# A change to a kernel

A Trainium2 kernel in raw Bass. Each change is traced through the code before it is run; then its result is given, and at the end why.

## The inputs

From the reference program:

~~~python
kernel_name = 'mk_dlrm_tower_d1_rec_r8_c9d72b'
~~~

The reference program's inputs, by name, type and shape:

~~~text
dense_ctx: float32 [1024, 16]
ids: int32 [1024, 39]
tbl_0: float32 [1000, 16]
tbl_1: float32 [1000, 16]
tbl_2: float32 [1250, 16]
tbl_3: float32 [125000, 16]
tbl_4: float32 [12500, 16]
tbl_5: float32 [1000, 16]
tbl_6: float32 [12500, 16]
tbl_7: float32 [1250, 16]
tbl_8: float32 [1000, 16]
tbl_9: float32 [1250, 16]
tbl_10: float32 [1250, 16]
tbl_11: float32 [1000, 16]
tbl_12: float32 [1000, 16]
tbl_13: float32 [125000, 16]
tbl_14: float32 [1000, 16]
tbl_15: float32 [1250, 16]
tbl_16: float32 [125000, 16]
tbl_17: float32 [1000, 16]
tbl_18: float32 [1250, 16]
tbl_19: float32 [125000, 16]
tbl_20: float32 [1000, 16]
tbl_21: float32 [12500, 16]
tbl_22: float32 [1000, 16]
tbl_23: float32 [1250, 16]
tbl_24: float32 [1250, 16]
tbl_25: float32 [12500, 16]
tbl_26: float32 [1250, 16]
tbl_27: float32 [125000, 16]
tbl_28: float32 [125000, 16]
tbl_29: float32 [125000, 16]
tbl_30: float32 [12500, 16]
tbl_31: float32 [1250, 16]
tbl_32: float32 [125000, 16]
tbl_33: float32 [125000, 16]
tbl_34: float32 [1000, 16]
tbl_35: float32 [1000, 16]
tbl_36: float32 [125000, 16]
tbl_37: float32 [1250, 16]
tbl_38: float32 [12500, 16]
W_top1: float32 [272, 512]
b_top1: float32 [512]
W_top2: float32 [512, 256]
b_top2: float32 [256]
W_top3: float32 [256, 1]
L0_rec_w0: float32 [1521, 128]
L0_rec_b0: float32 [128]
L0_rec_w1: float32 [4992, 128]
L0_rec_b1: float32 [128]
L0_rec_w2: float32 [4992, 128]
L0_rec_b2: float32 [128]
~~~

## The kernel

This version passes the check below.

~~~python
from contextlib import ExitStack
import numpy as np
import concourse.bass as bass
from concourse import mybir
ALU = mybir.AluOpType
ACT = mybir.ActivationFunctionType
F32 = mybir.dt.float32
F32R = mybir.dt.float32r
I32 = mybir.dt.int32
P = 128
F = 39
D = 16
S = 128
BATCH = 1024
POINTS = BATCH * D
BLOCK_SAMPLES = P // D
QBLOCKS = 4
QPOINTS = QBLOCKS * P
QUADS = POINTS // QPOINTS
QSAMPLES = QBLOCKS * BLOCK_SAMPLES
SEGQ = 8
SEGMENTS = QUADS // SEGQ
SEGB = SEGQ * QSAMPLES
DISTS = F // 2 + 1
DT = 3
TILES = -(-DISTS // DT)
ROWS = DT * F
LAST_ROWS = (DISTS - (TILES - 1) * DT) * F
GROUPS = 10
GW = 4 * S
FX = F + 1
RING = 5
PARTS = P // F
LROWS = PARTS * F
LOOKUPS = -(-QSAMPLES // PARTS)
H1, H2 = 512, 256
ACT_GROUPS = (0, 2, 4, 5, 7, 9)
DVE_GROUPS = {1: 0, 3: 2, 6: 5, 8: 7}
SLOT = {0: 0, 4: 1, 2: 2, 5: 3, 7: 4, 9: 5}
NA, ND, SLOTS = len(ACT_GROUPS), len(DVE_GROUPS), len(SLOT)
STORED = 16 * 2 * PARTS
CHAIN = 4
LOOKS = (range(0), range(0, 2), range(2, 8), range(8, LOOKUPS))
EARLY = 5
XD_AHEAD = QBLOCKS
def bass_dlrm_cin_tower(nc, t):
    with ExitStack() as ctx:
        def sb(name, shape, dt=F32):
            return ctx.enter_context(nc.sbuf_tensor(name, shape, dt))
        def psum(name, shape):
            return ctx.enter_context(nc.psum_tensor(name, shape, F32))
        def sem(name):
            return ctx.enter_context(nc.semaphore(name))
        ident = sb("ident", [P, P])
        mask = sb("mask", [P, BLOCK_SAMPLES])
        idx = sb("idx", [LROWS, QUADS * LOOKUPS], I32)
        idx_raw = sb("idx_raw", [LROWS, QUADS * LOOKUPS], I32)
        idx_now = sb("idx_now", [LROWS, LOOKUPS], I32)
        base = sb("base", [LROWS, 1])
        looked = sb("looked", [LROWS, LOOKUPS, D])
        fields = sb("fields", [ROWS, QPOINTS])
        pairs = sb("pairs", [P, TILES, QPOINTS])
        w0 = sb("w0", [ROWS, TILES, S])
        w0t = sb("w0t", [ROWS, TILES, S])
        w1h = sb("w1h", [P, F * S], F32R)
        w1l = sb("w1l", [P, F * S], F32R)
        w2 = sb("w2", [P, F, S])
        b0 = sb("b0", [P, 1])
        b2 = sb("b2", [P, 1])
        b2x = sb("b2x", [P, 1])
        x = sb("x", [P, QBLOCKS, FX])
        v32 = sb("v32", [P, QPOINTS])
        vh = sb("vh", [P, QPOINTS], F32R)
        vl = sb("vl", [P, QPOINTS], F32R)
        m = sb("m", [P, 2, SLOTS, GW])
        r = sb("r", [P, 2, SLOTS // 2, GW])
        y = sb("y", [P, 2, S])
        xd = sb("xd", [P, XD_AHEAD, FX, BLOCK_SAMPLES])
        g = sb("g", [P, FX, SEGB])
        z1 = sb("z1", [P, BATCH])
        z2 = sb("z2", [P, BATCH])
        bt1 = sb("bt1", [P, H1 // P])
        bt2 = sb("bt2", [P, H2 // P])
        wt3 = sb("wt3", [P, H2 // P])
        w1raw = g[:].rearrange("p i b -> p (i b)")[:, 0:F * S]
        idx_f = r[0:LROWS, 0, 0, 0:QUADS * LOOKUPS]
        wt1 = pairs[:, 0:2, :]
        wt2 = pairs[:, 2:4, :].rearrange("p a (c n) -> p (a c) n", n=H2)
        wt1d = pairs[0:D, 4, :]
        dense = pairs[0:D, 5:7, :]
        hidden = m[:].rearrange("p a c n -> p (a c) n")
        h1 = hidden[:, 0:8, :].rearrange("p (a f) n -> p a f n", a=2)
        h2 = hidden[:, 8:12, :].rearrange("p (a f) n -> p a f n", a=2)
        out_row = r[0:1, 0, 0:2, :]
        pt = psum("pt", [P, RING, GW])
        pv = psum("pv", [P, QPOINTS])
        pg = psum("pg", [P, GW])
        px = psum("px", [P, GW])
        pxt = px[:, 0:QBLOCKS * F].rearrange("p (c i) -> p c i", i=F)
        pz = px[:, SEGB:2 * SEGB]
        idx_in = sem("idx_in")
        consts_in = sem("consts_in")
        w0_in = sem("w0_in")
        w1_in = sem("w1_in")
        w2_in = sem("w2_in")
        mlp_in = sem("mlp_in")
        prep = sem("prep")
        idx_ready = sem("idx_ready")
        w0_ready = sem("w0_ready")
        w1h_ready = sem("w1h_ready")
        w1l_ready = sem("w1l_ready")
        b2_ready = sem("b2_ready")
        idx_staged = sem("idx_staged")
        looked_up = sem("looked_up")
        xt_stored = sem("xt_stored")
        fields_in = sem("fields_in")
        pairs_in = [sem(f"pairs_in{i}") for i in range(TILES)]
        pairs_ready = sem("pairs_ready")
        pairs_used = sem("pairs_used")
        xt_turned = sem("xt_turned")
        x_one = sem("x_one")
        x_ready = sem("x_ready")
        vh_ready = sem("vh_ready")
        v32_ready = sem("v32_ready")
        vl_ready = sem("vl_ready")
        t_ready = sem("t_ready")
        act_scaled = sem("act_scaled")
        dve_scaled = sem("dve_scaled")
        pool_added = sem("pool_added")
        chain = sem("chain")
        xd_ready = sem("xd_ready")
        g_made = sem("g_made")
        g_kept = sem("g_kept")
        l2_done = sem("l2_done")
        z_kept = sem("z_kept")
        z1_kept = sem("z1_kept")
        h_made = sem("h_made")
        h_kept = sem("h_kept")
        out_done = sem("out_done")
        xt_dram = t["xt"]
        block = ctx.enter_context(nc.Block())
        @block.sync
        def _(sp):
            sp.dma_start(idx_raw[:], t["ids"]).then_inc(idx_in, 16)
            sp.dma_start(base[:], t["base"]).then_inc(idx_in, 16)
            sp.dma_start(w0[:], t["w0"]).then_inc(w0_in, 16)
            sp.dma_start(w0t[:], t["w0t"]).then_inc(w0_in, 16)
            sp.dma_start(ident[:], t["ident"]).then_inc(consts_in, 16)
            sp.dma_start(mask[:], t["mask"]).then_inc(consts_in, 16)
            sp.dma_start(b0[:], t["b0"]).then_inc(consts_in, 16)
            sp.dma_start(b2[:], t["b2"]).then_inc(consts_in, 16)
            sp.dma_start(w1raw.rearrange("p (i s) -> p i s", s=S), t["w1"].rearrange("(i j) s -> j i s", j=S)).then_inc(w1_in, 16)
            for half in range(2):
                sp.dma_start(m[:, half, SLOT[GROUPS - 1], 3 * S:4 * S], t["b1"].partition_broadcast(P)).then_inc(consts_in, 16)
            def store(q):
                sp.wait_ge(looked_up, (q + 1) * (16 * LOOKUPS))
                for part in range(PARTS):
                    n = min(LOOKUPS, QSAMPLES - part * LOOKUPS)
                    src = looked[part * F:(part + 1) * F, 0:n, :].rearrange("f c d -> f (c d)")
                    for copy in range(2):
                        dst = xt_dram[copy * F:(copy + 1) * F, bass.ds(q * QPOINTS + part * (LOOKUPS * D), n * D)]
                        sp.dma_start(dst, src).then_inc(xt_stored, 16)
            def rows_of(q, first, step, n):
                return bass.AP(tensor=xt_dram.tensor, offset=q * QPOINTS + first * POINTS,
                               ap=[[step * POINTS, n], [POINTS, F], [1, QPOINTS]])
            def load(q):
                sp.wait_ge(xt_stored, (q + 1) * STORED)
                sp.wait_ge(pairs_ready, q * TILES + 1)
                sp.wait_ge(xt_turned, q + 1)
                sp.dma_start(fields[:], rows_of(q, 0, 0, DT)).then_inc(fields_in, 16)
                for tile in range(TILES):
                    sp.wait_ge(pairs_used, q * TILES + tile + 1)
                    n = DT if tile < TILES - 1 else LAST_ROWS // F
                    sp.dma_start(pairs[0:n * F, tile, :], rows_of(q, tile * DT, 1, n)).then_inc(pairs_in[tile], 16)
            store(0)
            load(0)
            store(1)
            sp.dma_start(w2[:], t["w2"].rearrange("(i j) s -> j i s", j=S)).then_inc(w2_in, 16)
            sp.dma_start(bt1[:], t["bt1"]).then_inc(mlp_in, 16)
            sp.dma_start(bt2[:], t["bt2"]).then_inc(mlp_in, 16)
            sp.dma_start(wt3[:], t["wt3"]).then_inc(mlp_in, 16)
            with sp.Fori(1, QUADS - 1) as q:
                load(q)
                store(q + 1)
            load(QUADS - 1)
            sp.wait_ge(pairs_used, (QUADS + 1) * TILES)
            sp.dma_start(wt1, t["wt1"].rearrange("(c p) n -> p c n", p=P)).then_inc(mlp_in, 16)
            sp.dma_start(wt1d, t["wt1d"]).then_inc(mlp_in, 16)
            sp.dma_start(dense.rearrange("p a n -> p (a n)"), t["dense"]).then_inc(mlp_in, 16)
            sp.dma_start(wt2, t["wt2"].rearrange("(c p) n -> p c n", p=P)).then_inc(mlp_in, 16)
            sp.wait_ge(h_kept, 2 * (H1 + H2) // P + 2)
            sp.dma_start(t["out"], out_row.rearrange("p a n -> p (a n)")).then_inc(out_done, 16)
            sp.wait_ge(out_done, 16)
        @block.gpsimd
        def _(pool):
            pool.sem_inc(pool_added, 4)
            pool.wait_ge(idx_ready, 1)
            def stage(q, first=False):
                if not first:
                    pool.wait_ge(xt_stored, q * STORED)
                nc.gpsimd.tensor_copy(idx_now[:], idx[:, bass.ds(q * LOOKUPS, LOOKUPS)]).then_inc(idx_staged, 1)
            def lookups(which):
                for n in which:
                    nc.gpsimd.indirect_dma_start(
                        out=looked[:, n, :], out_offset=None, in_=t["tables"],
                        in_offset=bass.IndirectOffsetOnAxis(ap=idx_now[:, n:n + 1], axis=0),
                    ).then_inc(looked_up, 16)
            def diagonal(q, c):
                b = q * QBLOCKS + c
                pool.wait_ge(x_ready, q * 2 + (3 if c < 3 else 4))
                pool.wait_ge(g_made, b + 1)
                nc.gpsimd.tensor_tensor(
                    xd[:, c, :, :], x[:, c, :].unsqueeze(2).to_broadcast([P, FX, BLOCK_SAMPLES]),
                    mask[:].unsqueeze(1).to_broadcast([P, FX, BLOCK_SAMPLES]), ALU.mult).then_inc(xd_ready, 1)
            def add(q, c):
                par, b = c % 2, q * QBLOCKS + c
                pool.wait_ge(act_scaled, b * NA + NA + 4)
                pool.wait_ge(dve_scaled, b * ND + ND + 3)
                pool.wait_ge(chain, b * CHAIN + 2)
                nc.gpsimd.tensor_tensor(r[:, par, 0:2, :], m[:, par, 0:2, :], m[:, par, 2:4, :], ALU.add).then_inc(pool_added, 1)
                pool.wait_ge(pool_added, b * 2 + 5)
                nc.gpsimd.tensor_tensor(r[:, par, 0, :], r[:, par, 0, :], r[:, par, 1, :], ALU.add).then_inc(pool_added, 1)
            for q in range(3):
                stage(q, first=(q == 0))
                pool.wait_ge(idx_staged, q + 1)
                lookups(range(LOOKUPS))
            pool.wait_ge(consts_in, 96)
            pool.wait_ge(x_one, 1)
            def quad(q, look):
                for c in range(QBLOCKS):
                    diagonal(q, c)
                    if look and c == 1:
                        pool.wait_ge(idx_staged, q + 4)
                    add(q, c)
                    if look and c == 0:
                        stage(q + 3)
                    if look:
                        lookups(LOOKS[c])
            with pool.Fori(0, QUADS - 3) as q:
                quad(q, True)
            with pool.Fori(QUADS - 3, QUADS) as q:
                quad(q, False)
        @block.tensor
        def _(pe):
            pe.sem_inc(g_made, XD_AHEAD)
            pe.sem_inc(pairs_used, TILES)
            pe.sem_inc(xt_turned, 1)
            def layer0(q, between=None):
                pe.wait_ge(fields_in, (q + 1) * 16)
                pe.wait_ge(x_ready, q * 2 + 2)
                for c in range(QBLOCKS):
                    n = ROWS if c == 0 else F
                    mm = pe.transpose(px[:, c * F:c * F + n], fields[0:n, c * P:(c + 1) * P], ident[0:n, 0:n])
                mm.then_inc(xt_turned, 1)
                pe.wait_ge(v32_ready, q * 2 + 2)
                pe.wait_ge(vh_ready, q * 2 + 2)
                for tile in range(TILES):
                    if tile == 3 and between:
                        between()
                    rows = ROWS if tile < TILES - 1 else LAST_ROWS
                    pe.wait_ge(pairs_ready, q * TILES + tile + 2)
                    mm = pe.matmul(pv[:, :], w0[0:rows, tile, :], pairs[0:rows, tile, :],
                                   start=(tile == 0), stop=(tile == TILES - 1))
                    mm.then_inc(pairs_used, 1)
            def layer1(q, c, between=None):
                b = q * QBLOCKS + c
                pe.wait_ge(vh_ready, q * 2 + (3 if c < 3 else 4))
                pe.wait_ge(vl_ready, q * 2 + (1 if c < 3 else 2))
                pts = slice(c * P, (c + 1) * P)
                for n in range(GROUPS):
                    if n == RING and between:
                        between()
                    last = (n + RING) % GROUPS
                    before = b if n >= RING else b - 1
                    if last in ACT_GROUPS:
                        pe.wait_ge(act_scaled, before * NA + NA + ACT_GROUPS.index(last) + 1)
                    else:
                        pe.wait_ge(dve_scaled, before * ND + ND + list(DVE_GROUPS).index(last) + 1)
                    cols = slice(n * GW, min((n + 1) * GW, F * S))
                    w = cols.stop - cols.start
                    out = pt[:, n % RING, 0:w]
                    pe.matmul(out, vh[:, pts], w1h[:, cols], start=True, stop=False)
                    pe.matmul(out, vh[:, pts], w1l[:, cols], start=False, stop=False)
                    pe.matmul(out, vl[:, pts], w1h[:, cols], start=False, stop=True).then_inc(t_ready, 1)
            def gram(q, c):
                par, b = c % 2, q * QBLOCKS + c
                pe.wait_ge(chain, b * CHAIN + 3 * CHAIN)
                pe.wait_ge(xd_ready, b + 1)
                pe.wait_ge(g_kept, b + 1)
                pe.matmul(pg[:, 0:FX * BLOCK_SAMPLES], y[:, par, :],
                          xd[:, c, :, :].rearrange("p i b -> p (i b)"), start=True, stop=True).then_inc(g_made, 1)
            def layer2(seg, more):
                pe.wait_ge(w2_in, 16)
                pe.wait_ge(g_kept, (seg + 1) * (SEGQ * QBLOCKS) + 1)
                pe.wait_ge(z_kept, seg + 1)
                if more:
                    pe.wait_ge(x_ready, (seg + 1) * (SEGQ * 2) + 4)
                for i in range(F):
                    mm = pe.matmul(pz, w2[:, i, :], g[:, i, :], start=(i == 0), stop=(i == F - 1))
                mm.then_inc(l2_done, 1)
            def hidden1(half):
                cols = slice(half * 512, (half + 1) * 512)
                for f in range(H1 // P):
                    out = pt[:, f, :]
                    fs = slice(f * P, (f + 1) * P)
                    if half:
                        pe.wait_ge(h_kept, f + 1)
                    pe.matmul(out, wt1[:, 0, fs], z1[:, cols], start=True, stop=False)
                    pe.matmul(out, wt1[:, 1, fs], z2[:, cols], start=False, stop=False)
                    pe.matmul(out, wt1d[:, fs], dense[:, half, :], start=False, stop=True).then_inc(h_made, 1)
            def quad(q, more):
                layer1(q, 2, lambda: gram(q, 0))
                if more:
                    layer0(q + 1, lambda: gram(q, 1))
                    layer1(q, 3, lambda: gram(q, 2))
                    layer1(q + 1, 0)
                    layer1(q + 1, 1, lambda: gram(q, 3))
                else:
                    layer1(q, 3, lambda: gram(q, 1))
                    gram(q, 2)
                    pe.wait_ge(mlp_in, 7 * 16)
                    pe.wait_ge(z_kept, SEGMENTS)
                    pe.wait_ge(z1_kept, SEGMENTS - 1)
                    pe.wait_ge(act_scaled, (QUADS * QBLOCKS + 1) * NA)
                    pe.wait_ge(dve_scaled, (QUADS * QBLOCKS + 1) * ND)
                    hidden1(0)
                    gram(q, 3)
            pe.wait_ge(consts_in, 96)
            pe.wait_ge(w0_ready, 1)
            layer0(0)
            pe.wait_ge(w1h_ready, 1)
            pe.wait_ge(w1l_ready, 1)
            layer1(0, 0)
            layer1(0, 1)
            with pe.Fori(0, SEGMENTS - 1) as seg:
                with pe.Fori(0, SEGQ) as k:
                    quad(seg * SEGQ + k, True)
                layer2(seg, True)
            with pe.Fori(QUADS - SEGQ, QUADS - 1) as q:
                quad(q, True)
            quad(QUADS - 1, False)
            layer2(SEGMENTS - 1, False)
            pe.wait_ge(z_kept, SEGMENTS + 1)
            pe.wait_ge(z1_kept, SEGMENTS)
            hidden1(1)
            kept = 2 * H1 // P
            for half in range(2):
                for f in range(H2 // P):
                    pe.wait_ge(h_kept, kept)
                    out = pt[:, 2 * half + f, :]
                    for c in range(H1 // P):
                        mm = pe.matmul(out, wt2[:, c, f * P:(f + 1) * P], h1[:, half, c, :],
                                       start=(c == 0), stop=(c == H1 // P - 1))
                    mm.then_inc(h_made, 1)
            kept += 2 * H2 // P
            for half in range(2):
                pe.wait_ge(h_kept, kept)
                out = (pv if half else pg)[0:1, :]
                for c in range(H2 // P):
                    mm = pe.matmul(out, wt3[:, c:c + 1], h2[:, half, c, :], start=(c == 0), stop=(c == H2 // P - 1))
                mm.then_inc(h_made, 1)
        @block.scalar
        def _(act):
            act.sem_inc(act_scaled, NA)
            act.sem_inc(g_kept, 1)
            act.sem_inc(z_kept, 1)
            act.sem_inc(x_ready, 2)
            act.sem_inc(v32_ready, 2)
            act.sem_inc(vh_ready, 2)
            act.wait_ge(consts_in, 96)
            nc.scalar.activation(b2x[:], b2[:], ACT.Copy, scale=float(D)).then_inc(b2_ready, 1)
            act.wait_ge(w1_in, 16)
            nc.scalar.activation(w1h[:], w1raw, ACT.Copy).then_inc(w1h_ready, 1)
            def keep_x(q, part, first=False):
                blocks = slice(0, 3) if part == 0 else slice(3, 4)
                before = q * QBLOCKS - 1 + part
                act.wait_ge(xt_turned, q + 2)
                if not first:
                    act.wait_ge(dve_scaled, before * ND + ND)
                    act.wait_ge(xd_ready, before)
                    act.wait_ge(act_scaled, before * NA + NA)
                nc.scalar.activation(x[:, blocks, 0:F], pxt[:, blocks, :], ACT.Copy).then_inc(x_ready, 1)
            def keep_v(q, part, first=False):
                pts = slice(0, 3 * P) if part == 0 else slice(3 * P, 4 * P)
                before = q * QBLOCKS - 1 + part
                act.wait_ge(pairs_used, (q + 2) * TILES)
                if not first:
                    act.wait_ge(t_ready, before * GROUPS)
                    act.wait_ge(vl_ready, q * 2)
                nc.scalar.activation(vh[:, pts], pv[:, pts], ACT.Identity, bias=b0[:, 0:1]).then_inc(vh_ready, 1)
                nc.scalar.activation(v32[:, pts], pv[:, pts], ACT.Identity, bias=b0[:, 0:1]).then_inc(v32_ready, 1)
            def scale(q, c, groups=ACT_GROUPS):
                par, b = c % 2, q * QBLOCKS + c
                if 0 in groups:
                    act.wait_ge(x_ready, q * 2 + (3 if c < 3 else 4))
                    act.wait_ge(pool_added, b * 2 + 1)
                    act.wait_ge(chain, b * CHAIN + 1)
                for n in groups:
                    act.wait_ge(t_ready, b * GROUPS + n + 1)
                    fs = range(4 * n, min(4 * n + 4, F))
                    for i in fs:
                        s = slice((i % 4) * S, (i % 4 + 1) * S)
                        ins = nc.scalar.activation(m[:, par, SLOT[n], s], pt[:, n % RING, s], ACT.Copy, scale=x[:, c, i:i + 1])
                    ins.then_inc(act_scaled, 1)
            def keep_g(q, c, k):
                b = q * QBLOCKS + c
                act.wait_ge(g_made, b + XD_AHEAD + 1)
                nc.scalar.activation(g[:, :, bass.ds(k * QSAMPLES + c * BLOCK_SAMPLES, BLOCK_SAMPLES)],
                                     pg[:, 0:FX * BLOCK_SAMPLES].rearrange("p (i b) -> p i b", i=FX),
                                     ACT.Copy).then_inc(g_kept, 1)
            made = [0]
            def keep_hidden(hid, bias, bank, half):
                for f in range(hid.shape[2]):
                    made[0] += 1
                    act.wait_ge(h_made, made[0])
                    nc.scalar.activation(hid[:, half, f, :], pt[:, bank + f, :], ACT.Relu, bias=bias[:, f:f + 1]).then_inc(h_kept, 1)
            def quad(q, k, more):
                scale(q, 2)
                keep_g(q, 0, k)
                if more:
                    keep_g(q, 1, k)
                    scale(q, 3, ACT_GROUPS[0:2])
                    keep_x(q + 1, 0)
                    keep_v(q + 1, 0)
                    scale(q, 3, ACT_GROUPS[2:])
                    keep_g(q, 2, k)
                    scale(q + 1, 0)
                    keep_x(q + 1, 1)
                    scale(q + 1, 1)
                    keep_g(q, 3, k)
                    keep_v(q + 1, 1)
                else:
                    scale(q, 3)
                    keep_g(q, 1, k)
                    keep_g(q, 2, k)
                    act.wait_ge(mlp_in, 7 * 16)
                    act.wait_ge(pool_added, QUADS * QBLOCKS * 2 + 2)
                    act.wait_ge(chain, (QUADS * QBLOCKS + 1) * CHAIN)
                    keep_hidden(h1, bt1, 0, 0)
                    keep_g(q, 3, k)
            def keep_z(seg):
                act.wait_ge(g_kept, (seg + 1) * (SEGQ * QBLOCKS) + 1)
                nc.scalar.activation(z1[:, bass.ds(seg * SEGB, SEGB)], g[:, F, :], ACT.Copy).then_inc(z1_kept, 1)
                act.wait_ge(l2_done, seg + 1)
                nc.scalar.activation(z2[:, bass.ds(seg * SEGB, SEGB)], pz, ACT.Identity, bias=b2x[:, 0:1]).then_inc(z_kept, 1)
            act.wait_ge(x_one, 1)
            for part in range(2):
                keep_x(0, part, first=True)
                keep_v(0, part, first=True)
            act.wait_ge(b2_ready, 1)
            scale(0, 0)
            scale(0, 1)
            with act.Fori(0, SEGMENTS - 1) as seg:
                with act.Fori(0, SEGQ) as k:
                    quad(seg * SEGQ + k, k, True)
                keep_z(seg)
            with act.Fori(QUADS - SEGQ, QUADS - 1) as q:
                quad(q, q - (QUADS - SEGQ), True)
            quad(QUADS - 1, SEGQ - 1, False)
            keep_z(SEGMENTS - 1)
            keep_hidden(h1, bt1, 0, 1)
            for half in range(2):
                keep_hidden(h2, bt2, 2 * half, half)
            for half in range(2):
                act.wait_ge(h_made, 2 * (H1 + H2) // P + 1 + half)
                nc.scalar.activation(out_row[:, half, :], (pv if half else pg)[0:1, :], ACT.Copy).then_inc(h_kept, 1)
        @block.vector
        def _(dve):
            dve.sem_inc(dve_scaled, ND)
            dve.sem_inc(chain, 2 * CHAIN)
            dve.sem_inc(pairs_ready, 1)
            nc.vector.memset(x[:, :, F:FX], 1.0).then_inc(x_one, 1)
            dve.wait_ge(idx_in, 32)
            nc.vector.tensor_copy(idx_f, idx_raw[:]).then_inc(prep, 1)
            dve.wait_ge(prep, 1)
            nc.vector.tensor_scalar(idx[:], idx_f, base[:, 0:1], None, ALU.add).then_inc(idx_ready, 1)
            dve.wait_ge(w0_in, 32)
            nc.vector.tensor_tensor(w0[:], w0[:], w0t[:], ALU.add).then_inc(w0_ready, 1)
            dve.wait_ge(w1h_ready, 1)
            nc.vector.tensor_tensor(w1l[:], w1raw, w1h[:].bitcast(F32), ALU.subtract).then_inc(w1l_ready, 1)
            def product(q, tile):
                n = DT if tile < TILES - 1 else LAST_ROWS // F
                dve.wait_ge(fields_in, (q + 1) * 16)
                dve.wait_ge(pairs_in[tile], (q + 1) * 16)
                nc.vector.tensor_tensor(pairs[0:n * F, tile, :], pairs[0:n * F, tile, :], fields[0:n * F, :],
                                        ALU.mult).then_inc(pairs_ready, 1)
            def split(q, part):
                pts = slice(0, 3 * P) if part == 0 else slice(3 * P, 4 * P)
                dve.wait_ge(v32_ready, q * 2 + part + 3)
                nc.vector.tensor_tensor(vl[:, pts], v32[:, pts], vh[:, pts].bitcast(F32), ALU.subtract).then_inc(vl_ready, 1)
            def scale(q, c, j):
                par, b = c % 2, q * QBLOCKS + c
                n, onto = list(DVE_GROUPS.items())[j]
                if j == 0:
                    dve.wait_ge(x_ready, q * 2 + (3 if c < 3 else 4))
                dve.wait_ge(act_scaled, b * NA + NA + ACT_GROUPS.index(onto) + 1)
                dve.wait_ge(t_ready, b * GROUPS + n + 1)
                for i in range(4):
                    s = slice(i * S, (i + 1) * S)
                    ins = nc.vector.scalar_tensor_tensor(
                        out=m[:, par, SLOT[onto], s], in0=pt[:, n % RING, s], scalar=x[:, c, 4 * n + i:4 * n + i + 1],
                        in1=m[:, par, SLOT[onto], s], op0=ALU.mult, op1=ALU.add)
                ins.then_inc(dve_scaled, 1)
            def add(q, c, step):
                par, b = c % 2, q * QBLOCKS + c
                rr = r[:, par, :, :]
                if step == 0:
                    dve.wait_ge(act_scaled, b * NA + 2 * NA)
                    dve.wait_ge(dve_scaled, b * ND + 2 * ND)
                    out, a, o = rr[:, 2, :], m[:, par, 4, :], m[:, par, 5, :]
                elif step == 1:
                    dve.wait_ge(pool_added, b * 2 + 6)
                    dve.wait_ge(chain, b * CHAIN + 2 * CHAIN + step)
                    out, a, o = rr[:, 2, :], rr[:, 2, :], rr[:, 0, :]
                else:
                    dve.wait_ge(chain, b * CHAIN + 2 * CHAIN + step)
                if step == 2:
                    out, a, o = rr[:, 2, 0:2 * S], rr[:, 2, 0:2 * S], rr[:, 2, 2 * S:4 * S]
                if step == 3:
                    dve.wait_ge(g_made, b + XD_AHEAD - 1)
                    out, a, o = y[:, par, :], rr[:, 2, 0:S], rr[:, 2, S:2 * S]
                nc.vector.tensor_tensor(out, a, o, ALU.add).then_inc(chain, 1)
            def scale_and_add(q, c, q_before, c_before):
                for j in range(ND):
                    scale(q, c, j)
                    add(q_before, c_before, j)
            def quad(q, more, products):
                scale_and_add(q, 2, q, 1)
                if more:
                    for step in range(CHAIN):
                        add(q, 2, step)
                    for tile in range(EARLY if products else 0):
                        product(q + 2, tile)
                    for j in range(ND):
                        scale(q, 3, j)
                        if j == 1:
                            split(q + 1, 0)
                        if products and EARLY + j < TILES:
                            product(q + 2, EARLY + j)
                    scale_and_add(q + 1, 0, q, 3)
                    scale_and_add(q + 1, 1, q + 1, 0)
                    split(q + 1, 1)
                else:
                    scale_and_add(q, 3, q, 2)
                    for step in range(CHAIN):
                        add(q, 3, step)
            for tile in range(TILES):
                product(0, tile)
            split(0, 0)
            split(0, 1)
            dve.wait_ge(consts_in, 96)
            for j in range(ND):
                scale(0, 0, j)
            for j in range(ND):
                scale(0, 1, j)
                add(0, 0, j)
                product(1, j)
            for tile in range(ND, TILES):
                product(1, tile)
            with dve.Fori(0, QUADS - 2) as q:
                quad(q, True, True)
            quad(QUADS - 2, True, False)
            quad(QUADS - 1, False, False)
def _pair_rows():
    direct = -np.ones((DT, F, TILES), np.int64)
    swapped = direct.copy()
    for k in range(DISTS):
        tile, kk = divmod(k, DT)
        for i in range(F):
            j = (i + k) % F
            direct[kk, i, tile] = i * F + j
            if k:
                swapped[kk, i, tile] = j * F + i
    return direct.reshape(ROWS, TILES), swapped.reshape(ROWS, TILES)
def kernel(**inputs):
    import concourse.bacc as _bacc
    from concourse.bass_utils import run_bass_kernel_spmd as _run
    def at(name):
        return np.asarray(inputs[name])
    tables = [at(f"tbl_{f}") for f in range(F)]
    starts = np.cumsum([0] + [tb.shape[0] for tb in tables[:-1]])
    assert starts[-1] + tables[-1].shape[0] < 1 << 24
    w0 = at("L0_rec_w0")
    w0x = np.concatenate([w0, np.zeros((1, S), w0.dtype)])
    direct, swapped = _pair_rows()
    ids = np.zeros((QUADS, PARTS * LOOKUPS, F), np.int32)
    ids[:, 0:QSAMPLES] = at("ids").reshape(QUADS, QSAMPLES, F)
    ids = ids.reshape(QUADS, PARTS, LOOKUPS, F).transpose(1, 3, 0, 2)
    arrays = {
        "tables": np.concatenate(tables),
        "ids": ids.reshape(LROWS, QUADS * LOOKUPS),
        "base": np.tile(starts, PARTS).astype(np.float32).reshape(LROWS, 1),
        "ident": np.eye(P, dtype=np.float32),
        "mask": np.repeat(np.eye(BLOCK_SAMPLES, dtype=np.float32), D, axis=0),
        "w0": w0x[direct],
        "w0t": w0x[swapped],
        "w1": at("L0_rec_w1"),
        "w2": at("L0_rec_w2"),
        "b0": at("L0_rec_b0").reshape(S, 1),
        "b1": at("L0_rec_b1").reshape(S),
        "b2": at("L0_rec_b2").reshape(S, 1),
        "dense": at("dense_ctx").T,
        "wt1": at("W_top1")[0:2 * S],
        "wt1d": at("W_top1")[2 * S:],
        "wt2": at("W_top2"),
        "wt3": at("W_top3").reshape(H2 // P, P).T,
        "bt1": at("b_top1").reshape(H1 // P, P).T,
        "bt2": at("b_top2").reshape(H2 // P, P).T,
    }
    arrays = {k: np.ascontiguousarray(a) for k, a in arrays.items()}
    nc = _bacc.Bacc("TRN2", target_bir_lowering=False, num_devices=1)
    t = {k: nc.dram_tensor(k + "_dram", a.shape, mybir.dt.from_np(a.dtype), kind="ExternalInput").ap()
         for k, a in arrays.items()}
    t["out"] = nc.dram_tensor("out_dram", (1, BATCH), F32, kind="ExternalOutput").ap()
    t["xt"] = nc.dram_tensor("xt_dram", (2 * F, POINTS), F32, kind="Internal").ap()
    bass_dlrm_cin_tower(nc, t)
    res = _run(nc, [{k + "_dram": a for k, a in arrays.items()}], core_ids=[0])
    return res.results[0]["out_dram"].reshape(BATCH, 1)
~~~

## The check

Each version is built for the chip and then run in the instruction-level simulator with its race detector on. The run must end, and the outputs must be finite and agree with the reference within bounds. A version can fail by a data race, a semaphore race, a deadlock, NaN or inf, wrong values, a read of memory that it has not written, or a refusal by the build. The simulator fills memory that was never written with NaN and refuses most reads of bytes that still belong to an earlier tile. The race detector takes semaphore waits and drains, with what follows from them, as order. Queue order serves between TensorE's matmuls and transposes, except in the row-tile case below; on another engine it does not order a compute instruction's write after an earlier compute instruction's read, whatever the distance. It also counts as data races, when nothing orders them, two engines on one PSUM bank and 32-partition quadrant, reads included; two matmuls from different row tiles of one tiling mode into one bank and quadrant; and two Pool instructions in which different Q7 cores both read or both write the same 16 partitions, the cores being counted from each operand's start partition. A wait on an engine's compute instruction covers its earlier compute instructions. Most reads of SBUF or PSUM bytes last written under another tensor's name are refused, padding included.

## Change 1, to the kernel above

~~~diff
--- before.py
+++ after.py
@@ -69,7 +69,6 @@
         b2 = sb("b2", [P, 1])
         b2x = sb("b2x", [P, 1])
         x = sb("x", [P, QBLOCKS, FX])
-        v32 = sb("v32", [P, QPOINTS])
         vh = sb("vh", [P, QPOINTS], F32R)
         vl = sb("vl", [P, QPOINTS], F32R)
         m = sb("m", [P, 2, SLOTS, GW])
@@ -121,7 +120,6 @@
         x_one = sem("x_one")
         x_ready = sem("x_ready")
         vh_ready = sem("vh_ready")
-        v32_ready = sem("v32_ready")
         vl_ready = sem("vl_ready")
         t_ready = sem("t_ready")
         act_scaled = sem("act_scaled")
@@ -252,8 +250,7 @@
                     n = ROWS if c == 0 else F
                     mm = pe.transpose(px[:, c * F:c * F + n], fields[0:n, c * P:(c + 1) * P], ident[0:n, 0:n])
                 mm.then_inc(xt_turned, 1)
-                pe.wait_ge(v32_ready, q * 2 + 2)
-                pe.wait_ge(vh_ready, q * 2 + 2)
+                pe.wait_ge(vl_ready, q * 2 + 2)
                 for tile in range(TILES):
                     if tile == 3 and between:
                         between()
@@ -265,7 +262,7 @@
             def layer1(q, c, between=None):
                 b = q * QBLOCKS + c
                 pe.wait_ge(vh_ready, q * 2 + (3 if c < 3 else 4))
-                pe.wait_ge(vl_ready, q * 2 + (1 if c < 3 else 2))
+                pe.wait_ge(vl_ready, q * 2 + (3 if c < 3 else 4))
                 pts = slice(c * P, (c + 1) * P)
                 for n in range(GROUPS):
                     if n == RING and between:
@@ -365,7 +362,6 @@
             act.sem_inc(g_kept, 1)
             act.sem_inc(z_kept, 1)
             act.sem_inc(x_ready, 2)
-            act.sem_inc(v32_ready, 2)
             act.sem_inc(vh_ready, 2)
             act.wait_ge(consts_in, 96)
             nc.scalar.activation(b2x[:], b2[:], ACT.Copy, scale=float(D)).then_inc(b2_ready, 1)
@@ -386,9 +382,8 @@
                 act.wait_ge(pairs_used, (q + 2) * TILES)
                 if not first:
                     act.wait_ge(t_ready, before * GROUPS)
-                    act.wait_ge(vl_ready, q * 2)
+                act.wait_ge(vl_ready, q * 2 + part + 2)
                 nc.scalar.activation(vh[:, pts], pv[:, pts], ACT.Identity, bias=b0[:, 0:1]).then_inc(vh_ready, 1)
-                nc.scalar.activation(v32[:, pts], pv[:, pts], ACT.Identity, bias=b0[:, 0:1]).then_inc(v32_ready, 1)
             def scale(q, c, groups=ACT_GROUPS):
                 par, b = c % 2, q * QBLOCKS + c
                 if 0 in groups:
@@ -469,6 +464,7 @@
             dve.sem_inc(dve_scaled, ND)
             dve.sem_inc(chain, 2 * CHAIN)
             dve.sem_inc(pairs_ready, 1)
+            dve.sem_inc(vl_ready, 2)
             nc.vector.memset(x[:, :, F:FX], 1.0).then_inc(x_one, 1)
             dve.wait_ge(idx_in, 32)
             nc.vector.tensor_copy(idx_f, idx_raw[:]).then_inc(prep, 1)
@@ -486,8 +482,9 @@
                                         ALU.mult).then_inc(pairs_ready, 1)
             def split(q, part):
                 pts = slice(0, 3 * P) if part == 0 else slice(3 * P, 4 * P)
-                dve.wait_ge(v32_ready, q * 2 + part + 3)
-                nc.vector.tensor_tensor(vl[:, pts], v32[:, pts], vh[:, pts].bitcast(F32), ALU.subtract).then_inc(vl_ready, 1)
+                dve.wait_ge(vh_ready, q * 2 + part + 3)
+                nc.vector.scalar_tensor_tensor(out=vl[:, pts], in0=pv[:, pts], scalar=b0[:, 0:1], in1=vh[:, pts].bitcast(F32),
+                                               op0=ALU.add, op1=ALU.subtract).then_inc(vl_ready, 1)
             def scale(q, c, j):
                 par, b = c % 2, q * QBLOCKS + c
                 n, onto = list(DVE_GROUPS.items())[j]
~~~

### Trace

1. The diff, in order.
 - `v32` (one [P, 512] fp32 SBUF buffer) and the semaphore `v32_ready` go.
 - `layer0`: waits on `v32_ready` and `vh_ready` become `pe.wait_ge(vl_ready, q * 2 + 2)`.
 - `layer1`: the `vl_ready` threshold rises by 2.
 - Scalar: the initial `v32_ready` increment goes; `keep_v` waits `vl_ready, q * 2 + part + 2`, also when `first`; the second activation goes.
 - Vector: `dve.sem_inc(vl_ready, 2)` is new; `split` waits on `vh_ready` and reads `pv` (PSUM), `b0` and `vh` in one `scalar_tensor_tensor` into `vl`.

2. Leftover references to `v32` or `v32_ready`. The old waits stood in `layer0` and `split`, the increments in the scalar block. All are replaced or removed. No printed line names them any more.

3. Counts. `vl_ready` starts at 2; split(q,0) brings it to 2q+3 and split(q,1) to 2q+4. `vh_ready` starts at 2; keep_v(q,0) brings it to 2q+3 and keep_v(q,1) to 2q+4. So split's `q * 2 + part + 3` names exactly keep_v(q,part). For `vl_ready`, `keep_v` part 0 at 2q+2 names split(q-1,1), and part 1 at 2q+3 names split(q,0). `layer0(q)` at 2q+2 names split(q-1,1). `layer1(q,c)` at 2q+3 or 2q+4 names this quad's own split. The raise by 2 matches the new start value.

4. Can different increments satisfy a wait on `vl_ready`? Only the vector queue increments it. `sem_inc` precedes all splits, and split(q,1) needs keep_v(q,1), which waits for split(q,0)'s completion. The order of increments is therefore a single chain. `vh_ready` is likewise raised only by Scalar. Nothing ambiguous.

5. Bank conflict on `pv`: its [P, 512] fp32 fills one 2 KiB bank, and the Trainium skill's PSUM page says two engines on one bank and quadrant collide, reads included and even in disjoint columns. The accesses in one quad are: PE layer0(q), ACT keep_v(q,0), DVE split(q,0), ACT keep_v(q,1), DVE split(q,1), PE layer0(q+1).
 - layer0(q) to keep_v(q,0): `pairs_used, (q + 2) * TILES`, start 7 plus 7(q+1). Covered.
 - keep_v(q,0) to split(q,0): `vh_ready` 2q+3.
 - split(q,0) to keep_v(q,1): the new `vl_ready` 2q+3. Without it the two engines would read columns 0:384 and 384:512 of one bank together.
 - keep_v(q,1) to split(q,1): `vh_ready` 2q+4.
 - split(q,1) to layer0(q+1): `vl_ready` 2(q+1)+2 = 2q+4.
 For q=0 the thresholds are 2 (the initial value), 3, 3, 4, 4; for q=10 they are 22, 23, 23, 24, 24 on the `vl`/`vh` links. At the last q=31, layer0(32) does not exist; the final row into `pv` comes after layer1(31,3), which waited `vl_ready` 66, that is split(31,1). The chain is total.

6. layer0 lost its direct `vh_ready` wait: is ACT's read of `pv` still ahead of the overwrite? split(q,1) waited for keep_v(q,1), and ACT's earlier keep_v(q,0) is covered too. Order follows through `vl_ready`.

7. `vh` overwritten by keep_v(q,0): readers are layer1(q-1,0..2), closed by `t_ready, before * GROUPS` with before = 4q-1, and split(q-1,0), closed by `vl_ready` 2q+2. For part 1 the readers are layer1(q-1,3), `t_ready` 40q, and split(q-1,1), below 2q+3. `vl` overwritten by split(q,part): the same PE readers finished before keep_v(q,part), whose `vh_ready` increment split awaits. Both buffers hold.

8. Is `b0` loaded when DVE reads it? `split(0, 0)` stands before `dve.wait_ge(consts_in, 96)`. Six DMAs of 16 increment `consts_in`, total 96, `b0` among them. ACT passes `act.wait_ge(consts_in, 96)` before its keep_v, and split(0,0) waits for keep_v(0,0)'s increment. The load is therefore ordered through ACT.

9. Legality. The PSUM page allows a VectorE instruction one tensor input from PSUM: here only in0; in1 is SBUF and the scalar is a [P,1] fp32 pointer. All start at partition 0, so the quadrant rule is met. `scale` already uses the same opcode with a PSUM in0. The output stays F32R, as before, so the matmul operand is still written as F32R by its producer; the width 384 or 128 agrees across operands.

10. Values. Before: v32 = pv + b0 rounded to fp32, then minus vh. Now op0 adds b0 and op1 subtracts vh; VectorE computes in fp32. The residual is the same. in0 minus in1 is the needed direction, since in1 is vh.

11. Deadlock in the prologue. PE layer0(0) needs `vl_ready` 2, given at once by Vector. ACT: keep_x(0,0), keep_v(0,0), keep_x(0,1), then keep_v(0,1) waits for 3, i.e. split(0,0). DVE reaches that after product(0,0..6); those need load(0), whose `pairs_used` 1..7, `pairs_ready` 1 and `xt_turned` 1 are initial increments. `w1l` before them needs `w1h_ready`, which ACT makes earlier. split(0,0) then needs only keep_v(0,0), and split(0,1) needs keep_v(0,1). No cycle.

12. Deadlock in steady state, quad(q).
 - ACT does scale(q,3) groups 0 and 2, keep_x(q+1,0), keep_v(q+1,0). The last needs split(q,1), the end of DVE's previous quad, and layer0(q+1), which is before layer1(q,3) on PE.
 - DVE does scale(q,3,0), scale(q,3,1), which need only those two ACT groups, then split(q+1,0), needing keep_v(q+1,0).
 - ACT keep_v(q+1,1), at its quad's end, needs split(q+1,0), already issued by DVE with no dependence on later ACT work; split(q+1,1) then follows.
 - PE layer0(q+1) needs split(q,1). DVE issues it after scale_and_add(q,1,q,0), where `add(q,0,3)` waits `g_made` 4q+3, i.e. gram(q-1,2), inside layer1(q-1,3). keep_v(q,1) also follows keep_g(q-1,3), whose gram sits inside layer1(q,1). Both are earlier on PE than layer0(q+1).
 - The DVE tail: quad(QUADS-2) still runs both splits of q=31, and quad(31) none, matching ACT and PE.
 Every edge points backwards.

13. Neighbours on Vector: split(q+1,0) sits between scale(q,3,1) and product or scale; it writes only `vl`, which no Vector instruction reads, and reads `vh`, `b0` and `pv`, which Vector never writes. The two splits write disjoint columns. No same-engine hazard appears.

14. Weighing: no fault found. The riskiest new access is DVE's read of `pv` beside ACT's read of the same bank; `act.wait_ge(vl_ready, q * 2 + part + 2)` outside the `if not first` closes it, and `layer0`'s new wait closes the PE side. The forecast is a pass.

Verdict before the run: it passes the check (chance of passing: 93 in 100).

### Result

The version passed the check.

## Why change 1 passed

A near version failed with a data race:

~~~text
PsumBankConflict: PSUM bank conflict (core 0): DVE READ(pv) and the earlier Activation READ(pv) both use PSUM bank 5, partitions 0-31, and nothing orders them: the earlier instruction is Activation instruction #6 and engine DVE is only synchronized with Activation instructions through #4.
Prior Instruction I-1776 : ACT Activation wait:S[pairs_used]>=14 out=[dt.float32r@vh_set+384:[[512, 128], [1, 128]]] in=[dt.float32@pv_set+384:[[512, 128], [1, 128]], dt.float32@b0_set:[[1, 128], [1, 1]], 1, 0] func=ActivationFunctionType.Identity  update:S[vh_ready]++1
[cut]
~~~

From that version to this one:

~~~diff
--- before.py
+++ after.py
@@ -383,5 +383,5 @@
                 if not first:
                     act.wait_ge(t_ready, before * GROUPS)
-                    act.wait_ge(vl_ready, q * 2 + 2)
+                act.wait_ge(vl_ready, q * 2 + part + 2)
                 nc.scalar.activation(vh[:, pts], pv[:, pts], ACT.Identity, bias=b0[:, 0:1]).then_inc(vh_ready, 1)
             def scale(q, c, groups=ACT_GROUPS):
~~~

The easiest place to break was the opening pair on bank `pv`. `split` now reads `pv` on Vector, while `keep_v(0, 1, first=True)` reads columns 384:512 of the same bank on Scalar. The PSUM skill page and the checker both forbid two engines on one bank and quadrant, reads included.

The near version kept its `vl_ready` wait inside `if not first` at `q * 2 + 2`, so the opening call skipped it. Its message names Activation #6, writing `vh_set+384` with `pairs_used>=14`: counted from the code, `keep_v(0,1)`. Vector is synchronized only through #4, `keep_v(0,0)`. The Vector instruction is cut, but likely `split(0,0)`.

Here `act.wait_ge(vl_ready, q * 2 + part + 2)` stands outside the `if`. For q = 0, part 1 it waits for 3: the initial 2 plus the increment of `split(0,0)`. `split(0,1)` then follows by `vh_ready` 4, and `pe.wait_ge(vl_ready, q * 2 + 2)` keeps the next `layer0` behind it.

In later quads `scale(q+1,1)` already orders the pair: its `chain` wait, 16q + 21, is met by `add(q,3,0)`, which Vector issues after `split(q+1,0)`.

On a chip. No chip run of this version is shown, and a pass in the simulator leaves that open.

The trace in hindsight. The forecast was right, and step 5 decided it: it named the same-bank reads by Scalar and Vector and the new `vl_ready` wait.

Step 5's "Without it the two engines would read columns 0:384 and 384:512 of one bank together" is too wide. That holds for q = 0; for later quads the `chain` wait of `scale(q+1,1)` already orders the pair.

Step 12 is false in "which need only those two ACT groups": `scale(q,3,0)` and `scale(q,3,1)` also wait on `t_ready` for groups 1 and 3 of `layer1(q,3)`, and the first on `x_ready`. No cycle follows, since that work does not wait for `split(q+1,0)`.

The pass settles deadlock and values in the simulator.

To carry over. When a PSUM read moves to another engine, check every pair of engines reading that bank, and trace separately the first-trip call whose waits sit under `if not first`.
